# A change to a kernel

A Trainium2 kernel in raw Bass. Each change is traced through the code before it is run; then its result is given, and at the end why.

## The inputs

From the reference program:

~~~python
kernel_name = 'mk_gnn_ffn_d1_gnn_r8_cc42c7'
~~~

The reference program's inputs, by name, type and shape:

~~~text
x: float32 [6250, 256]
src: int32 [100000]
dst: int32 [100000]
L0_gnn_Wsrc: float32 [256, 256]
L0_gnn_bsrc: float32 [256]
L0_gnn_Wdst: float32 [256, 256]
L0_gnn_bdst: float32 [256]
L0_gnn_Wval: float32 [256, 256]
L0_gnn_bval: float32 [256]
L0_gnn_attn: float32 [1, 8, 32]
L0_ffn_gate_w: float32 [256, 16]
L0_ffn_gate_b: float32 [16]
L0_ffn_w1: float32 [16, 256, 512]
L0_ffn_b1: float32 [16, 512]
L0_ffn_w2: float32 [16, 512, 256]
L0_ffn_b2: float32 [16, 256]
L0_ffn_gamma: float32 [256]
L0_ffn_beta: float32 [256]
~~~

## The kernel

This version passes the check below. Parts that the changes do not touch are left out, as marked.

~~~python
from contextlib import ExitStack
import concourse.bass as bass
from concourse import mybir
F32 = mybir.dt.float32
BF16 = mybir.dt.bfloat16
I32 = mybir.dt.int32
U32 = mybir.dt.uint32
ALU = mybir.AluOpType
ACT = mybir.ActivationFunctionType
AX = mybir.AxisListType
P = 128
BIG = 1e38
EPS = 1e-5
def build_gnn_moe(nc, x, src, dst, Wsrc, bsrc, Wdst, bdst, Wval, bval, attn,
                  gate_w, gate_b, w1, b1, w2, b2, gamma, beta, out):
    N, D = x.shape
    E = src.shape[0]
    H = attn.shape[1]
    FH = D // H
    NE, _, F = w1.shape
    KB = D // P
    FB = F // P
    NT = -(-N // P)
    LAST = N - (NT - 1) * P
    J = 4
    R = 4
    COLS = -(-E // (P * R * J)) * R * J
    GROUPS = COLS // J
    REC = D + 2 * H
    ACC = D + H
    M1 = J + 1
# ... lines 32 to 37 stand in the diff
        def sb(name, shape, dt=F32):
            return ctx.enter_context(nc.sbuf_tensor(name, shape, dt))
        def sem(name):
            return ctx.enter_context(nc.semaphore(name))
# ... lines 42 to 47 left out
        expert_in = dram("expert_in", [MT * P, D])
        expert_out = dram("expert_out", [MT * P, D])
        node_x = sb("node_x", [P, NT, D])
        node_h = sb("node_h", [P, NT, D])
# ... lines 52 to 59 left out
        def part(at, *shape):
            n = 1
            for d in shape:
                n *= d
            v = arena[:, at:at + n]
            return v if len(shape) == 1 else v.rearrange("p (a b) -> p a b", a=shape[0])
# ... lines 66 to 79 left out
        ident = sb("ident", [P, P])
# ... lines 81 to 85 left out
        stats = sb("stats", [P, NT, 6])
        mv = sb("mv", [P, NT, 2])
        rstd = sb("rstd", [P, NT])
        sd = sb("sd", [P, NT])
# ... lines 90 to 99 left out
        top_w = sb("top_w", [P, 2, NT])
        slot = sb("slot", [P, S2], I32)
        tile_expert = sb("tile_expert", [P, MT], I32)
        b1_of = sb("b1_of", [P, FB, MT])
        epsc = sb("epsc", [P, 1])
        psum = ctx.enter_context(nc.psum_tensor("psum", [P, 8 * 512], F32))
        bank = [psum[:, 512 * k:512 * (k + 1)] for k in range(8)]
# ... lines 107 to 110 left out
        sv0f, sv1f, fd0f, fd1f, thf, msgf, rec0f, rec1f = (
            part(at, n) for at, n in ((0, 3584), (3584, 3584), (7168, 1792), (8960, 1792), (10752, 1792),
                                      (12544, 1848), (14392, 1904), (16296, 1904)))
        wT = sv0f[:, 0:KB * 3 * D].rearrange("p (k o) -> p k o", k=KB)
        w_raw = sv0f[:, KB * 3 * D:2 * KB * 3 * D].rearrange("p (m k) -> p m k", k=D)
# ... lines 116 to 132 left out
        node_rec = [sv0f[:, 0:TB * REC].rearrange("p (a b) -> p a b", a=TB),
                    sv1f[:, 0:TB * REC].rearrange("p (a b) -> p a b", a=TB)]
        node_car = [rec0f.rearrange("p (a b) -> p a b", a=TB), rec1f.rearrange("p (a b) -> p a b", a=TB)]
        u_sb = fd0f.rearrange("p (a b) -> p a b", a=TB)
        u_th = thf.rearrange("p (a b) -> p a b", a=TB)
        moves = sv0f[:, 1904:2016].rearrange("p (a b) -> p a b", a=TB)
        moved = sv0f[:, 2016:2128].rearrange("p (a b) -> p a b", a=TB)
        nmax = sv0f[:, 2128:2184].rearrange("p (a b) -> p a b", a=TB)
        nden = sv0f[:, 2184:2240].rearrange("p (a b) -> p a b", a=TB)
        yT_ps = psum[:, 0:TB * D]
        yT = fd1f
        W = NE * S2
        chosen = fd0f[:, 0:W].rearrange("p (e s) -> p e s", e=NE)
        taken = fd1f[:, 0:W]
        running = thf[:, 0:W]
        place = sv0f[:, 0:W]
        restart = sv0f[:, W:2 * W]
        chosen_bf = rec0f[:, 0:W // 2].bitcast(BF16)
        logits = sv1f[:, 1904:1904 + NT * NE].rearrange("p (t e) -> p t e", t=NT)
# ... lines 152 to 154 left out
        gate_w_sb = msgf[:, 1000:1000 + KB * NE].rearrange("p (k e) -> p k e", k=KB)
        gate_b_sb = msgf[:, 1032:1048]
        ends = msgf[:, 1050:1050 + 5 * NE].rearrange("p (k e) -> p k e", k=5)
        tile_of = msgf[:, 1140:1140 + MT]
        e_hot = msgf[0:NE, 1260:1260 + MT]
        b1_sb = rec0f[0:NE, 784:784 + F]
        b2_sb = rec0f[0:NE, 1296:1296 + D]
# ... lines 162 to 181 stand in the diff
        zeros_stored = sem("zeros_stored")
        w_turned = sem("w_turned")
        w_kept = sem("w_kept")
        var_ready = sem("var_ready")
        sd_ready = sem("sd_ready")
# ... lines 187 to 221 left out
        ffn_loaded = sem("ffn_loaded")
# ... lines 223 to 234 left out
        tile_sums_kept = sem("tile_sums_kept")
        ranks = sem("ranks")
        slot_ready = sem("slot_ready")
# ... lines 238 to 244 stand in the diff
        tok_turned = sem("tok_turned")
        tokT_ready = sem("tokT_ready")
        hidden = sem("hidden")
        hidT_ready = sem("hidT_ready")
# ... lines 249 to 263 stand in the diff
        attn_masked = sem("attn_masked")
        z_ready = sem("z_ready")
        silu_ready = sem("silu_ready")
# ... lines 267 to 272 left out
        msg_used = sem("msg_used")
        rec_ready = sem("rec_ready")
        rec_stored = [sem(f"rec_stored{b}") for b in range(2)]
# ... lines 276 to 290 stand in the diff
            for c in range(NBATCH + 1):
                for part_of_norm, tiles in ((0, range(0, 2)), (1, range(2, 5)), (2, range(5, 7))):
                    if c < NBATCH:
                        yield "norm", part_of_norm, c
                    if c:
# ... lines 296 to 308 stand in the diff
                if tail and g:
                    tail(g - 1, g - 1, g - 1)
            with eng.Fori(1, GROUPS // R) as i:
                for b in range(R):
                    head(i * R + b, b, R + b)
                    if tail:
                        tail(i * R + (b - 1) if b else (i - 1) * R + (R - 1), (b - 1) % R, R + b - 1)
            if tail:
# ... lines 317 to 337 stand in the diff
            sp.wait_ge(edges_padded, 2)
            full = E // COLS
            for arr, t in ((src, src_all), (dst, dst_all)):
                for a, z in ((0, 112), (112, full)):
                    sp.dma_start(t[a:z, 0:COLS], arr[a * COLS:z * COLS].rearrange("(p j) -> p j", j=COLS)).then_inc(edges_loaded, 16)
                sp.dma_start(t[full:full + 1, 0:E - full * COLS],
                             arr[full * COLS:E].rearrange("(p j) -> p j", p=1)).then_inc(edges_loaded, 16)
            sp.wait_ge(zeros_made, 1)
            zw = MT * D // 19
            sp.dma_start(expert_in.rearrange("(p r) d -> p (r d)", p=P).rearrange("p (a b) -> p a b", b=zw),
                         thf[:, 0:zw].unsqueeze(1).to_broadcast([P, 19, zw])).then_inc(zeros_stored, 16)
            def store_tile(t, s, least):
                sp.wait_ge(stage_ready, t + 1)
                sp.dma_start(sv_table[bass.ds(t * P, P), :], stage[s][:, 0:2 * D]).then_inc(stage_stored[s], 16)
                sp.dma_start(d_table[bass.ds(t * P, P), :], stage[s][:, 2 * D:3 * D]).then_inc(stage_stored[s], 16)
            node_tiles(sp, store_tile)
            rv = records.rearrange("(p j) r -> p j r", p=P)
            def store_group(g, b, least):
                sp.wait_ge(side_ready, g + 1)
                sp.wait_ge(rec_ready, g + 1)
                sp.dma_start(rv[:, bass.ds(g * J, J), :], rec[b % 2]).then_inc(rec_stored[b % 2], 16)
# ... lines 359 to 365 left out
            sp.dma_start(gate_b_sb, gate_b.rearrange("(a e) -> a e", a=1).to_broadcast([P, NE])).then_inc(gate_loaded, 16)
            sp.wait_ge(x2_ready, NBATCH)
            sp.dma_start(gamma_sb, gamma.rearrange("(a e) -> a e", a=1).to_broadcast([P, D])).then_inc(ffn_loaded, 16)
            sp.dma_start(beta_sb, beta.rearrange("(a e) -> a e", a=1).to_broadcast([P, D])).then_inc(ffn_loaded, 16)
# ... lines 370 to 376 stand in the diff
                sp.dma_start(tok[b], expert_in[bass.ds(i * P, P), :]).then_inc(tok_loaded[b], 16)
            def store_eout(i, b):
# ... lines 379 to 396 stand in the diff
            for c in range(NBATCH):
# ... lines 398 to 408 stand in the diff
            pool.memset(src_all[:, COLS - 352:], 0).then_inc(edges_padded, 1)
            pool.memset(dst_all[:, COLS - 352:], N).then_inc(edges_padded, 1)
            pool.memset(thf, 0.0).then_inc(zeros_made, 1)
            pool.memset(ident[:, :], 0.0).then_inc(consts_made, 1)
            pool.iota(iota_f[:, :], pattern=[[1, P]], base=0, channel_multiplier=0,
                      allow_small_or_imprecise_dtypes=True).then_inc(consts_made, 1)
            pool.iota(iota_p[:, :], pattern=[[1, 1]], base=0, channel_multiplier=1,
                      allow_small_or_imprecise_dtypes=True).then_inc(consts_made, 1)
            pool.memset(epsc[:, :], EPS).then_inc(consts_made, 1)
            pool.memset(upper[:, :], 1.0).then_inc(consts_made, 1)
            pool.memset(ones[:, :], 1.0).then_inc(consts_made, 1)
            pool.memset(head_of[:, :], 1.0).then_inc(consts_made, 1)
# ... lines 421 to 428 left out
            pool.wait_ge(consts_made, 7)
            pool.affine_select(out=upper[:, :], in_=upper[:, :], compare_op=ALU.is_ge, fill=0.0,
                               base=0, pattern=[[1, P]], channel_multiplier=-1).then_inc(consts_made, 1)
            pool.affine_select(out=head_of[:, :], in_=head_of[:, :], compare_op=ALU.is_ge, fill=0.0,
                               base=0, pattern=[[1, D]], channel_multiplier=-FH).then_inc(consts_made, 1)
            pool.wait_ge(consts_made, 9)
            pool.affine_select(out=head_of[:, :], in_=head_of[:, :], compare_op=ALU.is_ge, fill=0.0,
                               base=FH - 1, pattern=[[-1, D]], channel_multiplier=FH).then_inc(consts_made, 1)
            pool.affine_select(out=ident[:, :], in_=ident[:, :], compare_op=ALU.not_equal, fill=1.0,
                               base=0, pattern=[[-1, P]], channel_multiplier=1).then_inc(consts_made, 1)
            pool.wait_ge(stage_stored[0], 16 * 2 * ((NT + 1) // 2))
            pool.wait_ge(stage_stored[1], 16 * 2 * (NT // 2))
            def gather_group(g, b, least):
                pool.wait_ge(idx_ready, g + 1)
                pool.sem_inc(gathers_issued, 1)
                for j in range(J):
                    pool.indirect_dma_start(sv[b][:, j, :], None, sv_table,
                                            bass.IndirectOffsetOnAxis(idx_src[b][:, j:j + 1], 0)).then_inc(gathered[b], 16)
                    pool.indirect_dma_start(fd[b][:, j, :], None, d_table,
                                            bass.IndirectOffsetOnAxis(idx_dst[b][:, j:j + 1], 0)).then_inc(gathered[b], 16)
# ... lines 449 to 453 left out
            for c in range(NBATCH):
# ... lines 455 to 457 left out
                for k in range(TB):
                    t = c * TB + k
                    pool.indirect_dma_start(node_rec[b][:, k, :], None, records,
                                            bass.IndirectOffsetOnAxis(idx_last[:, t:t + 1], 0)).then_inc(node_gathered[b], 16)
                    pool.indirect_dma_start(node_car[b][:, k, :], None, lane_tails,
# ... lines 463 to 477 stand in the diff
                        pool.indirect_dma_start(got[b][h][:, k, :], None, expert_out,
                                                bass.IndirectOffsetOnAxis(slot[:, s:s + 1], 0)).then_inc(out_gathered[b], 16)
# ... lines 480 to 486 stand in the diff
                        ins = pe.transpose(bank[2 * m + k][:, o * P:(o + 1) * P],
                                           w_raw[:, 2 * m + o, k * P:(k + 1) * P], ident[:, :])
                    ins.then_inc(w_turned, 1)
            pe.wait_ge(w_kept, 6)
            def turn_tile(t, s, least):
                if least >= 2:
                    pe.wait_ge(hT_ready, t - 1)
                pe.wait_ge(row_ready, t + 1)
                for k in range(KB):
                    ins = pe.transpose(bank[s][:, k * P:(k + 1) * P], h_row[s][:, k * P:(k + 1) * P], ident[:, :])
                ins.then_inc(h_turned, 1)
            def project_tile(t, s, least):
                pe.wait_ge(hT_ready, t + 1)
                if least >= 2:
                    pe.wait_ge(stage_ready, t - 1)
                for k in range(KB):
                    pe.matmul(bank[2 + 2 * s][:, :], hT[s][:, k, :], wT[:, k, 0:2 * D], start=(k == 0), stop=(k == KB - 1))
                for k in range(KB):
                    ins = pe.matmul(bank[3 + 2 * s][:, 0:D], hT[s][:, k, :], wT[:, k, 2 * D:3 * D],
# ... lines 506 to 508 left out
            def turn_group(g, b, least):
                q = b % 2
                if least >= 2:
# ... lines 512 to 542 left out
            tail = rec[1][:, J - 1, :]
# ... lines 544 to 557 left out
            pe.transpose(bank[4][:, ACC:REC], lane_max, ident[0:H, 0:H]).then_inc(tails_back, 1)
            pe.wait_ge(gate_loaded, 32)
            for c in range(NBATCH):
# ... lines 561 to 563 left out
                for t in range(TB):
                    for k in range(KB):
                        ins = pe.transpose(yT_ps[:, t * D + k * P:t * D + (k + 1) * P],
                                           node_h[:, c * TB + t, k * P:(k + 1) * P], ident[:, :])
# ... lines 568 to 571 left out
                for t in range(TB):
                    for k in range(KB):
                        ins = pe.matmul(bank[5][:, t * NE:(t + 1) * NE], yT[:, t * D + k * P:t * D + (k + 1) * P],
# ... lines 575 to 585 left out
            pe.wait_ge(ffn_loaded, 16 * 4)
            pe.wait_ge(e_hot_ready, 1)
            for k in range(FB):
# ... lines 589 to 594 stand in the diff
                pe.wait_ge(tok_loaded[b], half16(i, b))
                for k in range(KB):
                    ins = pe.transpose(bank[b][:, k * P:(k + 1) * P], tok[b][:, k * P:(k + 1) * P], ident[:, :])
                ins.then_inc(tok_turned, 1)
            def half16(i, b):
                return (i - b) * 8 + 16
            def first_layer(i, b, again):
                pe.wait_ge(tokT_ready, i + 1)
                pe.wait_ge(w1_loaded[b], half16(i, b))
                if again:
                    pe.wait_ge(hidT_ready, i - 1)
                for f in range(FB):
                    for k in range(KB):
                        ins = pe.matmul(bank[2 + b][:, f * P:(f + 1) * P], w1_sb[b][:, k, f * P:(f + 1) * P],
                                        tokT[b][:, k, :], start=(k == 0), stop=(k == KB - 1))
                ins.then_inc(hidden, 1)
            def second_layer(i, b, again):
                pe.wait_ge(hidT_ready, i + 1)
                pe.wait_ge(w2_loaded[b], half16(i, b))
                if again:
                    pe.wait_ge(eout_ready, i - 1)
                for f in range(FB):
                    ins = pe.matmul(bank[4 + b][:, 0:D], hidT[b][:, f, :], w2_sb[b][:, f, :],
# ... lines 618 to 656 stand in the diff
                    act.wait_ge(h_turned, t - 1)
                act.wait_ge(h_normed, t + 1)
                act.copy(h_row[s], node_h[:, t, :]).then_inc(row_ready, 1)
            def keep_hT(t):
                s = t % 2
                if t >= 2:
                    act.wait_ge(projected, t - 1)
                act.wait_ge(h_turned, t + 1)
                act.copy(hT[s].rearrange("p k c -> p (k c)"), bank[s][:, 0:2 * P]).then_inc(hT_ready, 1)
            roots = 0
            for kind, piece, at in first_pass():
                if kind == "norm" and piece > 0:
                    roots += 1
# ... lines 670 to 675 stand in the diff
                        keep_hT(at - 1)
            keep_hT(NT - 1)
            def tanh_group(g, b, least):
                q = b % 2
                if least >= 2:
# ... lines 681 to 683 left out
            def exp_group(g, b, least):
                q = b % 2
                if least >= 2:
# ... lines 687 to 689 left out
                act.copy(rec[q][:, :, ACC:REC].rearrange("p j h -> p h j"), smax[:, :, 1:M1]).then_inc(side_ready, 1)
# ... lines 691 to 693 left out
            for c in range(NBATCH + 1):
                if c < NBATCH:
# ... lines 696 to 699 left out
                if c:
                    tiles = slice((c - 1) * TB, c * TB)
                    act.wait_ge(y_var_ready, c)
                    act.activation(sd[:, tiles], mv[:, tiles, 1], ACT.Sqrt, bias=epsc[:, 0:1]).then_inc(y_sd_ready, 1)
                    act.wait_ge(y_turned, c)
                    if c > 1:
                        act.wait_ge(gated, c - 1)
                    act.copy(yT, yT_ps).then_inc(yT_ready, 1)
# ... lines 708 to 741 stand in the diff
            def link(ins):
                n0[0] += 1
                ins.then_inc(p0, 1)
                dve.wait_ge(p0, n0[0])
            def tile_stats(v, tiles):
                for t in tiles:
                    ins = dve.bn_stats(stats[:, t, :], v[:, t, :])
                link(ins)
                for t in tiles:
                    ins = dve.bn_aggr(mv[:, t, :], stats[:, t, :])
                ins.then_inc(var_ready, 1)
            def normalize(v, to, tiles, roots):
                dve.wait_ge(sd_ready, roots)
                link(dve.reciprocal(rstd[:, tiles.start:tiles.stop], sd[:, tiles.start:tiles.stop]))
                for t in tiles:
                    ins = dve.tensor_scalar(to[:, t, :], v[:, t, :], mv[:, t, 0:1], rstd[:, t:t + 1],
                                            ALU.subtract, ALU.mult)
# ... lines 759 to 767 left out
            def edge_flags():
# ... lines 769 to 773 left out
                link(dve.tensor_single_scalar(low_i, dst_all[:, 0:COLS], P - 1, op=ALU.bitwise_and))
                link(dve.tensor_copy(dst_low[:, :], low_i))
                link(dve.tensor_single_scalar(low_i, dst_all[:, 0:COLS], 7, op=ALU.arith_shift_right))
# ... lines 777 to 783 stand in the diff
                link(dve.memset(seg_mask[:, :], -BIG))
                link(dve.memset(smax[:, :, :], 0.0))
                link(dve.memset(rec[1], 0.0))
                dve.wait_ge(prev_loaded, 16)
                dve.tensor_tensor(nflag[:, 1, 0:1], dst_all[:, 0:1], prev_dst[:, :], ALU.is_equal)
                link(dve.tensor_reduce(nflag[:, 2, 0:1], same[:, 1:COLS], AX.X, ALU.min))
                link(dve.tensor_tensor(chain[:, :], nflag[:, 1, 0:1], nflag[:, 2, 0:1], ALU.mult))
# ... lines 791 to 797 stand in the diff
                if piece == 0:
                    dve.wait_ge(x_loaded[at], 16 if at < NBATCH - 1 else 32)
                    tile_stats(node_x, tiles)
                elif piece == 1:
                    link(normalize(node_x, node_h, tiles, 2 * at + 1))
# ... lines 803 to 809 stand in the diff
            for b in range(R):
                link(dve.tensor_copy(idx_src[b][:, :], src_all[:, b * J:(b + 1) * J]))
                dve.tensor_copy(idx_dst[b][:, :], dst_all[:, b * J:(b + 1) * J]).then_inc(idx_ready, 1)
            dve.wait_ge(idx_ready, R)
            def silu_group(g, b, least):
                q = b % 2
                dve.wait_ge(tanh_ready, g + 1)
                dve.scalar_tensor_tensor(out=th[q], in0=th[q], scalar=1.0, in1=zT[q],
                                         op0=ALU.add, op1=ALU.mult).then_inc(silu_ready, 1)
            STEPS = 10 + J - 1
            def sum_group(g, b, least):
# ... lines 821 to 828 left out
                def cols(v, at, n):
                    return v[:, bass.ds(at, n)]
                mark(dve.tensor_scalar(seg_mask[:, 0:H * M1].rearrange("p (h j) -> p h j", h=H)[:, :, 1:M1],
                                       cols(same, col, J).unsqueeze(1).to_broadcast([P, H, J]),
                                       BIG, -BIG, ALU.mult, ALU.add))
# ... lines 834 to 848 left out
                dve.tensor_tensor(diff[:, :, :], score[:, :, :], smax[:, :, :], ALU.subtract).then_inc(diff_ready, 1)
# ... lines 850 to 892 left out
            deg, cum, tot, incl, start, last, lane, has = (nflag[:, k, :] for k in range(8))
# ... lines 894 to 913 left out
            dve.tensor_copy(idx_last[:, :], last).then_inc(node_idx_ready, 1)
# ... lines 915 to 928 left out
            dve.tensor_tensor(lane_exp[:, P:2 * P], lane_exp[:, P:2 * P], chainT[0:H, :], ALU.mult).then_inc(lane_factors, 1)
# ... lines 930 to 945 left out
            def link2(ins):
                k0[0] += 1
                ins.then_inc(p2, 1)
                dve.wait_ge(p2, k0[0])
            def join(c):
                b = c % 2
                own, before = node_rec[b], node_car[b]
# ... lines 953 to 955 left out
                dve.tensor_tensor(moves[:, :, H:2 * H], before[:, :, ACC:REC], nmax, ALU.subtract).then_inc(moves_ready, 1)
# ... lines 957 to 968 left out
                dve.tensor_tensor(u_sb, own[:, :, 0:D], before[:, :, 0:D], ALU.add).then_inc(node_used, 1)
                dve.wait_ge(node_used, c + 1)
                dve.tensor_tensor(u_sb, u_sb, node_h[:, c * TB:(c + 1) * TB, :], ALU.add).then_inc(u_ready, 1)
            def residual(c):
# ... lines 973 to 975 left out
                dve.scalar_tensor_tensor(out=v, in0=u_th, scalar=0.5, in1=v, op0=ALU.mult, op1=ALU.add).then_inc(x2_ready, 1)
# ... lines 977 to 990 left out
            def top_two(c):
                dve.wait_ge(gated, c + 1)
                tiles = range(c * TB, (c + 1) * TB)
                dve.tensor_tensor(logits[:, c * TB:(c + 1) * TB, :],
                                  bank[5][:, 0:TB * NE].rearrange("p (t e) -> p t e", t=TB),
                                  gate_b_sb.unsqueeze(1).to_broadcast([P, TB, NE]), ALU.add).then_inc(logits_ready, 1)
# ... lines 997 to 1016 left out
            dve.tensor_tensor(top_w[:, 1, :], top8[:, :, 1], top8[:, :, 0], ALU.subtract).then_inc(gap_ready, 1)
# ... lines 1018 to 1048 left out
            link2(dve.tensor_tensor(running, running, taken, ALU.subtract))
# ... lines 1050 to 1052 left out
            link2(ins)
            place3 = place.rearrange("p (e s) -> p e s", e=NE)
            link2(dve.tensor_tensor(place3, place3, base.unsqueeze(2).to_broadcast([P, NE, S2]), ALU.add))
            link2(dve.tensor_tensor(place3, place3, chosen, ALU.mult))
            link2(dve.tensor_reduce(taken[:, 0:S2], place3.rearrange("p e s -> p s e"), AX.X, ALU.add))
            dve.tensor_copy(slot[:, :], taken[:, 0:S2]).then_inc(slot_ready, 1)
            dve.wait_ge(slot_ready, 1)
            ended = restart[:, 0:MT * 8]
            link2(dve.memset(tile_of, 0.0))
            for k in range(2):
                e3 = restart[:, 0:MT * 8].rearrange("p (i e) -> p i e", e=8)
                link2(dve.tensor_tensor(e3, iota_f[:, 0:MT].unsqueeze(2).to_broadcast([P, MT, 8]),
                                        upto[:, 8 * k:8 * k + 8].unsqueeze(1).to_broadcast([P, MT, 8]), ALU.is_ge))
                link2(dve.tensor_reduce(taken[:, 200:200 + MT], e3, AX.X, ALU.add))
                link2(dve.tensor_tensor(tile_of, tile_of, taken[:, 200:200 + MT], ALU.add))
            link2(dve.tensor_scalar(tile_of, tile_of, float(NE - 1), None, ALU.min))
            link2(dve.tensor_copy(tile_expert[:, :], tile_of))
            dve.tensor_scalar(e_hot, tile_of[0:NE, :], iota_p[0:NE, 0:1], None, ALU.is_equal).then_inc(e_hot_ready, 1)
            c3 = fd1f[:, 0:NT * NE].rearrange("p (e t) -> p e t", e=NE)
            c4 = fd1f[:, NT * NE:2 * NT * NE].rearrange("p (e t) -> p e t", e=NE)
            for k, v in enumerate((c3, c4)):
                link2(dve.tensor_tensor(v, chosen[:, :, k * NT:(k + 1) * NT],
                                        top_w[:, k, :].unsqueeze(1).to_broadcast([P, NE, NT]), ALU.mult))
# ... lines 1076 to 1117 stand in the diff
          "w2": "L0_ffn_w2", "b2": "L0_ffn_b2", "gamma": "L0_ffn_gamma", "beta": "L0_ffn_beta"}
def kernel(**inputs):
    import numpy as _np
# ... lines 1121 to 1133 left out
~~~

## The check

Each version is built for the chip and then run in the instruction-level simulator with its race detector on. The run must end, and the outputs must be finite and agree with the reference within bounds. A version can fail by a data race, a semaphore race, a deadlock, NaN or inf, wrong values, a read of memory that it has not written, or a refusal by the build. The simulator fills memory that was never written with NaN and refuses most reads of bytes that still belong to an earlier tile. The race detector takes semaphore waits and drains, with what follows from them, as order. Queue order serves between TensorE's matmuls and transposes, except in the row-tile case below; on another engine it does not order a compute instruction's write after an earlier compute instruction's read, whatever the distance. It also counts as data races, when nothing orders them, two engines on one PSUM bank and 32-partition quadrant, reads included; two matmuls from different row tiles of one tiling mode into one bank and quadrant; and two Pool instructions in which different Q7 cores both read or both write the same 16 partitions, the cores being counted from each operand's start partition. A wait on an engine's compute instruction covers its earlier compute instructions. Most reads of SBUF or PSUM bytes last written under another tensor's name are refused, padding included.

## Change 1, to the kernel above

~~~diff
--- before.py
+++ after.py
@@ -32,6 +32,7 @@
     TB = 7
     NBATCH = NT // TB
     S2 = 2 * NT
+    GR = 3
     MT = 2 * (-(-(2 * NT * P + NE * (P - 1)) // (2 * P)))
     assert NT == TB * NBATCH and (NT - 3) % 2 == 0 and GROUPS % R == 0 and D == 256 and F == 512
     with ExitStack() as ctx:
@@ -162,20 +163,23 @@
         share = rec1f[:, 0:NT * NE].rearrange("p (t e) -> p t e", t=NT)
         gamma_sb = rec1f[:, 784:784 + D]
         beta_sb = rec1f[:, 1040:1040 + D]
-        share_t = rec1f[0:NE, 1296:1296 + 2 * P].rearrange("p (s c) -> p s c", s=2)
+        share_t = fd1f[0:NE, 0:TB * P]
+        b2_ps = psum[:, 1024:1024 + TB * D]
         w1_sb = [sv0f[:, 1024 * b:1024 * b + 1024].rearrange("p (k f) -> p k f", k=KB) for b in range(2)]
         w2_sb = [sv1f[:, 1024 * b:1024 * b + 1024].rearrange("p (k f) -> p k f", k=FB) for b in range(2)]
         tok = [sv0f[:, 2048 + 256 * b:2304 + 256 * b] for b in range(2)]
         tokT = [sv0f[:, 2560 + 256 * b:2816 + 256 * b].rearrange("p (k c) -> p k c", k=KB) for b in range(2)]
         hidT = [sv1f[:, 2048 + 512 * b:2560 + 512 * b].rearrange("p (k c) -> p k c", k=FB) for b in range(2)]
         eout = [thf[:, 256 * b:256 * b + 256] for b in range(2)]
-        got = [[(sv0f, sv1f)[b][:, 1792 * k:1792 * (k + 1)].rearrange("p (t d) -> p t d", t=TB)
-                for k in range(2)] for b in range(2)]
+        fdf = part(7168, 3584)
+        got = [[(sv0f, sv1f, fdf)[b][:, 1792 * k:1792 * (k + 1)].rearrange("p (t d) -> p t d", t=TB)
+                for k in range(2)] for b in range(GR)]
         block = ctx.enter_context(nc.Block())
         x_loaded = [sem(f"x_loaded{c}") for c in range(NBATCH)]
         x_padded = sem("x_padded")
         edges_padded = sem("edges_padded")
         edges_loaded = sem("edges_loaded")
+        weights_loaded = sem("weights_loaded")
         consts_loaded = sem("consts_loaded")
         consts_made = sem("consts_made")
         zeros_made = sem("zeros_made")
@@ -238,7 +242,7 @@
         e_hot_ready = sem("e_hot_ready")
         b1_turned = sem("b1_turned")
         routing_done = sem("routing_done")
-        tokens_sent = sem("tokens_sent")
+        tokens_sent = [sem(f"tokens_sent{c}") for c in range(NBATCH)]
         tok_loaded = [sem(f"tok_loaded{b}") for b in range(2)]
         w1_loaded = [sem(f"w1_loaded{b}") for b in range(2)]
         w2_loaded = [sem(f"w2_loaded{b}") for b in range(2)]
@@ -249,15 +253,15 @@
         expert_done = sem("expert_done")
         eout_ready = sem("eout_ready")
         eout_stored = [sem(f"eout_stored{b}") for b in range(2)]
-        out_gathered = [sem(f"out_gathered{b}") for b in range(2)]
-        got_used = sem("got_used")
+        out_gathered = [sem(f"out_gathered{b}") for b in range(GR)]
         share_turned = sem("share_turned")
         share_kept = sem("share_kept")
         b2_ready = sem("b2_ready")
         y_var = sem("y_var")
         y_sd = sem("y_sd")
+        base_ready = sem("base_ready")
         out_ready = sem("out_ready")
-        out_stored = [sem(f"out_stored{b}") for b in range(2)]
+        out_stored = [sem(f"out_stored{b}") for b in range(GR)]
         p2 = sem("p2_vector_done")
         gathers_issued = sem("gathers_issued")
         gathered = [sem(f"gathered{b}") for b in range(R)]
@@ -276,15 +280,17 @@
         hot_ready = sem("hot_ready")
         hot_used = sem("hot_used")
         def node_tiles(eng, head, tail=None):
-            for t in range(3):
+            first, steps = 7, 6
+            for t in range(first):
                 head(t, t % 2, t)
                 if tail and t:
                     tail(t - 1, (t - 1) % 2, t - 1)
-            with eng.Fori(0, (NT - 3) // 2) as i:
-                for k in range(3, 5):
-                    head(i * 2 + k, k % 2, k)
+            assert (NT - first) % steps == 0
+            with eng.Fori(0, (NT - first) // steps) as i:
+                for k in range(first, first + steps):
+                    head(i * steps + k, k % 2, k)
                     if tail:
-                        tail(i * 2 + (k - 1), (k - 1) % 2, k - 1)
+                        tail(i * steps + (k - 1), (k - 1) % 2, k - 1)
             if tail:
                 tail(NT - 1, (NT - 1) % 2, NT - 1)
         def first_pass():
@@ -296,13 +302,15 @@
                         for k in tiles:
                             yield "tile", None, (c - 1) * TB + k
         def expert_tiles(eng, step):
-            for i in range(2):
-                step(i, i, False, False)
-            with eng.Fori(1, MT // 2 - 1) as p:
-                for b in range(2):
-                    step(p * 2 + b, b, True, False)
-            for i in (MT - 2, MT - 1):
-                step(i, i % 2, True, i == MT - 1)
+            first, steps, rest = 4, 6, 2
+            for i in range(first):
+                step(i, i % 2, i, False)
+            assert (MT - first - rest) % steps == 0
+            with eng.Fori(0, (MT - first - rest) // steps) as p:
+                for k in range(first, first + steps):
+                    step(p * steps + k, k % 2, k, False)
+            for i in range(MT - rest, MT):
+                step(i, i % 2, i, i == MT - 1)
         def edge_groups(eng, head, tail=None):
             for g in range(R):
                 head(g, g, g)
@@ -317,21 +325,25 @@
                 tail(GROUPS - 1, R - 1, GROUPS - 1)
         @block.sync
         def _(sp):
-            for m, Wm in enumerate((Wsrc, Wval, Wdst)):
-                sp.dma_start(w_raw[:, 2 * m:2 * m + 2, :],
-                             Wm.rearrange("(o p) k -> p o k", p=P)).then_inc(consts_loaded, 16)
-            sp.wait_ge(x_padded, 1)
-            for c in range(NBATCH):
+            def load_x(c):
                 full = min(TB, (N - c * TB * P) // P)
                 sp.dma_start(node_x[:, c * TB:c * TB + full, :],
                              x[c * TB * P:(c * TB + full) * P, :].rearrange("(t p) d -> p t d", p=P)).then_inc(x_loaded[c], 16)
                 if full < TB:
+                    sp.wait_ge(x_padded, 1)
                     sp.dma_start(node_x[0:LAST, NT - 1, :], x[(NT - 1) * P:N, :]).then_inc(x_loaded[c], 16)
+            load_x(0)
+            for m, Wm in enumerate((Wsrc, Wval, Wdst)):
+                sp.dma_start(w_raw[:, 2 * m:2 * m + 2, :],
+                             Wm.rearrange("(o p) k -> p o k", p=P)).then_inc(weights_loaded, 16)
+            load_x(1)
             for m, bb in enumerate((bsrc, bval, bdst)):
                 sp.dma_start(bias3[:, m * D:(m + 1) * D],
                              bb.rearrange("(a d) -> a d", a=1).to_broadcast([P, D])).then_inc(consts_loaded, 16)
             sp.dma_start(attn_col[:, :], attn.rearrange("a h f -> (a h f)").rearrange("(k p) -> p k", p=P),
                          allow_slow_non_contiguous=True).then_inc(consts_loaded, 16)
+            for c in range(2, NBATCH):
+                load_x(c)
             sp.wait_ge(prev_set, 1)
             sp.dma_start(prev_dst[1:P, :], dst[0:(P - 1) * COLS].rearrange("(p j) -> p j", j=COLS)[:, COLS - 1:COLS],
                          allow_slow_non_contiguous=True).then_inc(prev_loaded, 16)
@@ -370,7 +382,8 @@
             sp.dma_start(b1_sb, b1).then_inc(ffn_loaded, 16)
             sp.dma_start(b2_sb, b2).then_inc(ffn_loaded, 16)
             sp.wait_ge(routing_done, 1)
-            sp.wait_ge(tokens_sent, 16 * S2)
+            for c in range(NBATCH):
+                sp.wait_ge(tokens_sent[c], 16 * 2 * TB)
             def load_tok(i, b, again):
                 if again:
                     sp.wait_ge(tok_turned, i - 1)
@@ -379,18 +392,29 @@
                 sp.wait_ge(eout_ready, i + 1)
                 sp.dma_start(expert_out[bass.ds(i * P, P), :], eout[b]).then_inc(eout_stored[b], 16)
             load_tok(0, 0, False)
-            def load_expert(i, b, again, last):
+            def load_expert(i, b, least, last):
                 if not last:
-                    load_tok(i + 1, 1 - b, again or (b == 1))
+                    load_tok(i + 1, 1 - b, least >= 1)
                 e = sp.value_load(tile_expert[0:1, bass.ds(i, 1)], min_val=0, max_val=NE - 1)
-                if again:
-                    sp.wait_ge(hidden, i - 1)
-                sp.dma_start(w1_sb[b].unsqueeze(1), w1[bass.ds(e, 1), :, :].rearrange("a (k p) f -> p a k f", p=P)).then_inc(w1_loaded[b], 16)
-                if again:
-                    sp.wait_ge(expert_done, i - 1)
-                sp.dma_start(w2_sb[b].unsqueeze(1), w2[bass.ds(e, 1), :, :].rearrange("a (k p) f -> p a k f", p=P)).then_inc(w2_loaded[b], 16)
-                if again:
+                def load_weights():
+                    if least >= 2:
+                        sp.wait_ge(hidden, i - 1)
+                    sp.dma_start(w1_sb[b].unsqueeze(1), w1[bass.ds(e, 1), :, :].rearrange("a (k p) f -> p a k f", p=P)).then_inc(w1_loaded[b], 16)
+                    if least >= 2:
+                        sp.wait_ge(expert_done, i - 1)
+                    sp.dma_start(w2_sb[b].unsqueeze(1), w2[bass.ds(e, 1), :, :].rearrange("a (k p) f -> p a k f", p=P)).then_inc(w2_loaded[b], 16)
+                if least >= 2:
+                    before = sp.value_load(tile_expert[0:1, bass.ds(i - 2, 1)], min_val=0, max_val=NE - 1)
+                    with sp.If(e != before):
+                        load_weights()
+                    with sp.Else():
+                        sp.wait_ge(hidden, i - 1)
+                        sp.sem_inc(w1_loaded[b], 16)
+                        sp.wait_ge(expert_done, i - 1)
+                        sp.sem_inc(w2_loaded[b], 16)
                     store_eout(i - 2, b)
+                else:
+                    load_weights()
             expert_tiles(sp, load_expert)
             store_eout(MT - 2, 0)
             store_eout(MT - 1, 1)
@@ -398,11 +422,12 @@
                 sp.wait_ge(out_ready, c + 1)
                 full = min(TB, (N - c * TB * P) // P)
                 sp.dma_start(out[c * TB * P:(c * TB + full) * P, :].rearrange("(t p) d -> p t d", p=P),
-                             got[c % 2][0][:, 0:full, :]).then_inc(out_stored[c % 2], 16)
+                             got[c % GR][0][:, 0:full, :]).then_inc(out_stored[c % GR], 16)
                 if full < TB:
-                    sp.dma_start(out[(NT - 1) * P:N, :], got[c % 2][0][0:LAST, full, :]).then_inc(out_stored[c % 2], 16)
-            sp.wait_ge(out_stored[0], 16 * ((NBATCH + 1) // 2 + 1))
-            sp.wait_ge(out_stored[1], 16 * (NBATCH // 2))
+                    sp.dma_start(out[(NT - 1) * P:N, :], got[c % GR][0][0:LAST, full, :]).then_inc(out_stored[c % GR], 16)
+            for b in range(GR):
+                stores = len(range(b, NBATCH, GR)) + ((NBATCH - 1) % GR == b)
+                sp.wait_ge(out_stored[b], 16 * stores)
         @block.gpsimd
         def _(pool):
             pool.memset(node_x[:, NT - 1, :], 0.0).then_inc(x_padded, 1)
@@ -463,15 +488,16 @@
                                             bass.IndirectOffsetOnAxis(idx_tail[:, t:t + 1], 0)).then_inc(node_gathered[b], 16)
             pool.wait_ge(slot_ready, 1)
             pool.wait_ge(zeros_stored, 16)
-            for s in range(S2):
-                pool.indirect_dma_start(expert_in, bass.IndirectOffsetOnAxis(slot[:, s:s + 1], 0),
-                                        node_h[:, s % NT, :], None).then_inc(tokens_sent, 16)
+            for t in range(NT):
+                for s in (t, NT + t):
+                    pool.indirect_dma_start(expert_in, bass.IndirectOffsetOnAxis(slot[:, s:s + 1], 0),
+                                            node_h[:, t, :], None).then_inc(tokens_sent[t // TB], 16)
             for b in range(2):
                 pool.wait_ge(eout_stored[b], 16 * (MT // 2))
             for c in range(NBATCH):
-                b = c % 2
-                if c >= 2:
-                    pool.wait_ge(out_stored[b], 16 * (c // 2))
+                b = c % GR
+                if c >= GR:
+                    pool.wait_ge(out_stored[b], 16 * (c // GR))
                 for k in range(TB):
                     for h in range(2):
                         s = h * NT + c * TB + k
@@ -480,7 +506,7 @@
         @block.tensor
         def _(pe):
             pe.wait_ge(consts_made, 11)
-            pe.wait_ge(consts_loaded, 16 * 7)
+            pe.wait_ge(weights_loaded, 16 * 3)
             for m in range(3):
                 for k in range(KB):
                     for o in range(2):
@@ -589,6 +615,19 @@
                 ins = pe.matmul(bank[0][:, k * MT:(k + 1) * MT], b1_sb[:, k * P:(k + 1) * P], e_hot, start=True, stop=True)
             ins.then_inc(b1_turned, 1)
             pe.wait_ge(routing_done, 1)
+            for c in range(NBATCH):
+                if c:
+                    pe.wait_ge(share_kept, c)
+                for k in range(TB):
+                    ins = pe.transpose(psum[0:NE, k * P:(k + 1) * P], share[:, c * TB + k, :], ident[:, :])
+                ins.then_inc(share_turned, 1)
+                pe.wait_ge(share_kept, c + 1)
+                if c:
+                    pe.wait_ge(base_ready, c)
+                for k in range(TB):
+                    ins = pe.matmul(b2_ps[:, k * D:(k + 1) * D], share_t[:, k * P:(k + 1) * P], b2_sb, start=True, stop=True)
+                ins.then_inc(b2_ready, 1)
+            pe.wait_ge(base_ready, NBATCH)
             def turn(i, b, again):
                 if again:
                     pe.wait_ge(tokT_ready, i - 1)
@@ -618,39 +657,21 @@
                                     start=(f == 0), stop=(f == FB - 1))
                 ins.then_inc(expert_done, 1)
             turn(0, 0, False)
-            def expert_step(i, b, again, last):
+            def expert_step(i, b, least, last):
                 if not last:
-                    turn(i + 1, 1 - b, again or b == 1)
-                first_layer(i, b, again)
-                if again or b == 1:
-                    second_layer(i - 1, 1 - b, PREV_AGAIN[0])
-            PREV_AGAIN = [False]
-            expert_step(0, 0, False, False)
-            expert_step(1, 1, False, False)
-            expert_step(2, 0, True, False)
-            PREV_AGAIN[0] = True
-            expert_step(3, 1, True, False)
-            with pe.Fori(2, MT // 2 - 1) as p:
-                for b in range(2):
-                    expert_step(p * 2 + b, b, True, False)
-            expert_step(MT - 2, 0, True, False)
-            expert_step(MT - 1, 1, True, True)
+                    turn(i + 1, 1 - b, least >= 1)
+                first_layer(i, b, least >= 2)
+                if least >= 1:
+                    second_layer(i - 1, 1 - b, least >= 3)
+            expert_tiles(pe, expert_step)
             second_layer(MT - 1, 1, True)
-            for t in range(NT):
-                s = t % 2
-                if t >= 2:
-                    pe.wait_ge(share_kept, t - 1)
-                pe.transpose(bank[s][0:NE, 0:P], share[:, t, :], ident[:, :]).then_inc(share_turned, 1)
-                pe.wait_ge(share_kept, t + 1)
-                if t >= 2:
-                    pe.wait_ge(got_used, t - 1)
-                pe.matmul(bank[2 + s][:, 0:D], share_t[:, s, :], b2_sb, start=True, stop=True).then_inc(b2_ready, 1)
         @block.scalar
         def _(act):
-            for n in range(6):
-                m, k = n // 2, n % 2
-                act.wait_ge(w_turned, n + 1)
-                act.copy(wT[:, k, m * D:(m + 1) * D], bank[n][:, 0:D]).then_inc(w_kept, 1)
+            def keep_weights():
+                for n in range(6):
+                    m, k = n // 2, n % 2
+                    act.wait_ge(w_turned, n + 1)
+                    act.copy(wT[:, k, m * D:(m + 1) * D], bank[n][:, 0:D]).then_inc(w_kept, 1)
             def keep_row(t):
                 s = t % 2
                 if t >= 2:
@@ -670,6 +691,8 @@
                     act.wait_ge(var_ready, roots)
                     tiles = slice(at * TB, (at + 1) * TB)
                     act.activation(sd[:, tiles], mv[:, tiles, 1], ACT.Sqrt, bias=epsc[:, 0:1]).then_inc(sd_ready, 1)
+                    if roots == 2:
+                        keep_weights()
                 elif kind == "tile":
                     keep_row(at)
                     if at:
@@ -708,34 +731,32 @@
             act.wait_ge(gap_ready, 1)
             act.activation(top_w[:, 1, :], top_w[:, 1, :], ACT.Exp).then_inc(gap_exp, 1)
             act.wait_ge(routing_done, 1)
+            for c in range(NBATCH):
+                if c:
+                    act.wait_ge(b2_ready, c)
+                act.wait_ge(share_turned, c + 1)
+                act.copy(share_t, psum[0:NE, 0:TB * P]).then_inc(share_kept, 1)
             def keep_tokT(i, b, again):
                 if again:
                     act.wait_ge(hidden, i - 1)
                 act.wait_ge(tok_turned, i + 1)
                 act.copy(tokT[b].rearrange("p k c -> p (k c)"), bank[b][:, 0:2 * P]).then_inc(tokT_ready, 1)
             keep_tokT(0, 0, False)
-            def act_step(i, b, again, last):
+            def act_step(i, b, least, last):
                 if not last:
-                    keep_tokT(i + 1, 1 - b, again or b == 1)
+                    keep_tokT(i + 1, 1 - b, least >= 1)
                 act.wait_ge(hidden, i + 1)
-                if again:
+                if least >= 2:
                     act.wait_ge(expert_done, i - 1)
                 for f in range(FB):
                     ins = act.activation(hidT[b][:, f, :], bank[2 + b][:, f * P:(f + 1) * P], ACT.Relu,
                                          bias=b1_of[:, f, bass.ds(i, 1)])
                 ins.then_inc(hidT_ready, 1)
             expert_tiles(act, act_step)
-            for t in range(NT):
-                s = t % 2
-                if t >= 2:
-                    act.wait_ge(b2_ready, t - 1)
-                act.wait_ge(share_turned, t + 1)
-                act.copy(share_t[:, s, :], bank[s][0:NE, 0:P]).then_inc(share_kept, 1)
-                if t % TB == TB - 1:
-                    c = t // TB
-                    act.wait_ge(y_var, c + 1)
-                    act.activation(sd[:, c * TB:(c + 1) * TB], mv[:, c * TB:(c + 1) * TB, 1], ACT.Sqrt,
-                                   bias=epsc[:, 0:1]).then_inc(y_sd, 1)
+            for c in range(NBATCH):
+                act.wait_ge(y_var, c + 1)
+                act.activation(sd[:, c * TB:(c + 1) * TB], mv[:, c * TB:(c + 1) * TB, 1], ACT.Sqrt,
+                               bias=epsc[:, 0:1]).then_inc(y_sd, 1)
         @block.vector
         def _(dve):
             n0 = [0]
@@ -777,7 +798,7 @@
                 link(dve.tensor_copy(dst_high[:, :], low_i))
                 dve.wait_ge(consts_made, 11)
                 link(dve.tensor_copy(iota_bf[:, :], iota_f[:, :]))
-                dve.wait_ge(consts_loaded, 16 * 7)
+                dve.wait_ge(consts_loaded, 16 * 4)
                 dve.wait_ge(attn_masked, 3)
                 link(dve.tensor_tensor(attn_head[:, :, :], attn_head[:, :, :],
                                        attn_col[:, :].unsqueeze(2).to_broadcast([P, KB, H]), ALU.mult))
@@ -791,7 +812,7 @@
             for kind, piece, at in first_pass():
                 if kind == "tile":
                     if at == 0:
-                        dve.wait_ge(consts_loaded, 16 * 7)
+                        dve.wait_ge(consts_loaded, 16 * 4)
                     add_bias(at)
                     continue
                 tiles = range(at * TB, (at + 1) * TB)
@@ -803,7 +824,7 @@
                     tile_stats(node_h, tiles)
                 else:
                     normalize(node_h, node_h, tiles, 2 * at + 2).then_inc(h_normed, TB)
-                if (piece, at) == (2, 0):
+                if (piece, at) == (2, 3):
                     edge_flags()
             dve.wait_ge(stage_stored[0], 16 * 2 * ((NT + 1) // 2))
             dve.wait_ge(stage_stored[1], 16 * 2 * (NT // 2))
@@ -1076,42 +1097,53 @@
             link2(dve.tensor_tensor(share.rearrange("p t e -> p e t"), c3, c4, ALU.add))
             dve.wait_ge(b1_turned, 1)
             dve.tensor_copy(b1_of[:, :, :].rearrange("p k i -> p (k i)"), bank[0][:, 0:FB * MT]).then_inc(routing_done, 1)
-            def keep_eout(i, b, again, last):
+            dve.wait_ge(ffn_loaded, 16 * 4)
+            link2(dve.tensor_tensor(node_x[:, :, :], node_x[:, :, :],
+                                    beta_sb.unsqueeze(1).to_broadcast([P, NT, D]), ALU.add))
+            for c in range(NBATCH):
+                dve.wait_ge(b2_ready, c + 1)
+                dve.wait_ge(tokens_sent[c], 16 * 2 * TB)
+                v = node_h[:, c * TB:(c + 1) * TB, :]
+                dve.tensor_tensor(v, v, b2_ps.rearrange("p (t d) -> p t d", t=TB), ALU.add).then_inc(base_ready, 1)
+            dve.wait_ge(base_ready, NBATCH)
+            def keep_eout(i, b, least, last):
                 dve.wait_ge(expert_done, i + 1)
-                if again:
+                if least >= 2:
                     dve.wait_ge(eout_stored[b], (i - b) * 8)
                 dve.tensor_copy(eout[b], bank[4 + b][:, 0:D]).then_inc(eout_ready, 1)
             expert_tiles(dve, keep_eout)
-            dve.wait_ge(ffn_loaded, 16 * 4)
-            for c in range(NBATCH):
-                b = c % 2
-                g0, g1 = got[b]
-                dve.wait_ge(out_gathered[b], 16 * 2 * TB * (c // 2 + 1))
-                for k in range(TB):
-                    t = c * TB + k
-                    dve.scalar_tensor_tensor(out=g1[:, k, :], in0=g1[:, k, :], scalar=top_w[:, 1, t:t + 1],
-                                             in1=node_h[:, t, :], op0=ALU.mult, op1=ALU.add)
-                    dve.wait_ge(b2_ready, t + 1)
-                    dve.scalar_tensor_tensor(out=g0[:, k, :], in0=g0[:, k, :], scalar=top_w[:, 0, t:t + 1],
-                                             in1=bank[2 + t % 2][:, 0:D], op0=ALU.mult, op1=ALU.add).then_inc(got_used, 1)
-                dve.wait_ge(got_used, (c + 1) * TB)
-                link2(dve.tensor_tensor(g0, g0, g1, ALU.add))
-                for k in range(TB):
-                    ins = dve.bn_stats(stats[:, c * TB + k, :], g0[:, k, :])
-                link2(ins)
-                for k in range(TB):
-                    ins = dve.bn_aggr(mv[:, c * TB + k, :], stats[:, c * TB + k, :])
-                ins.then_inc(y_var, 1)
-                dve.wait_ge(y_sd, c + 1)
-                link2(dve.reciprocal(rstd[:, c * TB:(c + 1) * TB], sd[:, c * TB:(c + 1) * TB]))
-                for k in range(TB):
-                    t = c * TB + k
-                    ins = dve.tensor_scalar(g0[:, k, :], g0[:, k, :], mv[:, t, 0:1], rstd[:, t:t + 1],
-                                            ALU.subtract, ALU.mult)
-                link2(ins)
-                link2(dve.tensor_tensor(g0, g0, gamma_sb.unsqueeze(1).to_broadcast([P, TB, D]), ALU.mult))
-                link2(dve.tensor_tensor(g0, g0, beta_sb.unsqueeze(1).to_broadcast([P, TB, D]), ALU.add))
-                dve.tensor_tensor(g0, g0, node_x[:, c * TB:(c + 1) * TB, :], ALU.add).then_inc(out_ready, 1)
+            for c in range(NBATCH + 1):
+                if c < NBATCH:
+                    g0, g1 = got[c % GR]
+                    tiles = range(c * TB, (c + 1) * TB)
+                    dve.wait_ge(out_gathered[c % GR], 16 * 2 * TB * (c // GR + 1))
+                    for k, t in enumerate(tiles):
+                        ins = dve.scalar_tensor_tensor(out=g1[:, k, :], in0=g1[:, k, :], scalar=top_w[:, 1, t:t + 1],
+                                                       in1=node_h[:, t, :], op0=ALU.mult, op1=ALU.add)
+                    link2(ins)
+                    for k, t in enumerate(tiles):
+                        ins = dve.scalar_tensor_tensor(out=g0[:, k, :], in0=g0[:, k, :], scalar=top_w[:, 0, t:t + 1],
+                                                       in1=g1[:, k, :], op0=ALU.mult, op1=ALU.add)
+                    link2(ins)
+                    for k, t in enumerate(tiles):
+                        ins = dve.bn_stats(stats[:, t, :], g0[:, k, :])
+                    link2(ins)
+                    for t in tiles:
+                        ins = dve.bn_aggr(mv[:, t, :], stats[:, t, :])
+                    ins.then_inc(y_var, 1)
+                if c:
+                    g0 = got[(c - 1) % GR][0]
+                    tiles = range((c - 1) * TB, c * TB)
+                    dve.wait_ge(y_sd, c)
+                    link2(dve.reciprocal(rstd[:, tiles.start:tiles.stop], sd[:, tiles.start:tiles.stop]))
+                    for k, t in enumerate(tiles):
+                        ins = dve.scalar_tensor_tensor(out=g0[:, k, :], in0=g0[:, k, :], scalar=mv[:, t, 0:1],
+                                                       in1=gamma_sb, op0=ALU.subtract, op1=ALU.mult)
+                    link2(ins)
+                    for k, t in enumerate(tiles):
+                        ins = dve.scalar_tensor_tensor(out=g0[:, k, :], in0=g0[:, k, :], scalar=rstd[:, t:t + 1],
+                                                       in1=node_x[:, t, :], op0=ALU.mult, op1=ALU.add)
+                    ins.then_inc(out_ready, 1)
 _NAMES = {"x": "x", "src": "src", "dst": "dst", "Wsrc": "L0_gnn_Wsrc", "bsrc": "L0_gnn_bsrc", "Wdst": "L0_gnn_Wdst",
           "bdst": "L0_gnn_bdst", "Wval": "L0_gnn_Wval", "bval": "L0_gnn_bval", "attn": "L0_gnn_attn",
           "gate_w": "L0_ffn_gate_w", "gate_b": "L0_ffn_gate_b", "w1": "L0_ffn_w1", "b1": "L0_ffn_b1",
~~~

### Trace

1. Hunks in order.
- `GR = 3`.
- `share_t` moves to `fd1f[0:NE, 0:TB*P]`. `b2_ps` is PSUM columns 1024 to 2815. `got` gets a third pair in `fdf`.
- Semaphores: `weights_loaded`, `tokens_sent[c]` and `base_ready` are added, `out_gathered` and `out_stored` become triples, and `got_used` goes.
- `node_tiles` and `expert_tiles` are unrolled by 6.
- SP: the x, weight and bias loads are reordered. Expert weight loads are skipped under `sp.If(e != before)`. Output stores rotate over three buffers.
- Pool: the scatter is reordered and the gather rotates by 3.
- PE: it waits `weights_loaded`, the share/b2 phase moves before the experts, and the expert steps use `least`.
- ACT: `keep_weights` moves, and so do the share copies.
- DVE: `consts_loaded` waits drop to 64, `edge_flags` moves to (2, 3), beta and b2 are folded in early, and the final loop is pipelined.

2. Constants. `moves` holds TB*2H = 112 columns, so H = 8. `gate_b_sb` has 16 columns, so NE = 16. `share` ends at 784 = NT*16, so NT = 49 and NBATCH = 7. MT = 2*ceil((12544+2032)/256) = 114, and `zw` = 114*256/19 = 1536 agrees. The new asserts give (49-7)%6 = 0 and (114-4-2)%6 = 0, and both hold.

3. `node_tiles`. Static t = 0..6. The loop has 7 trips: trip 0 does 7..12, trip 3 does 25..30, trip 6 does 43..48. Parity k%2 matches because the step is even. The tail at k=7 is tile 6, slot 0, and the last tail is 48. Every tile occurs once.

4. Start-up loads. Weights now count on `weights_loaded`, three increments, and PE waits 48. `consts_loaded` gets three biases and `attn_col`, which is 64, matching both printed DVE waits. Could the last x tile race the pad memset? `sp.wait_ge(x_padded, 1)` precedes the `node_x[0:LAST, NT - 1, :]` load, and the other batch-6 load covers tiles 42..47 only. DVE waits 32 for batch 6, so the memset is ordered too.

5. `keep_weights` at `roots == 2`. ACT signals `sd_ready` 2 first, then waits `w_turned`, which PE reaches with only loads and constants behind it. `keep_row(0)` comes later in `first_pass`. PE does not touch banks 0 to 5 again before `pe.wait_ge(w_kept, 6)`. No cycle forms.

6. `edge_flags` at (2, 3). By then tiles are being projected. Could it overwrite a staging buffer? Its `memset(rec[1], 0.0)`, `seg_mask` and `smax` results had to survive the whole first pass when made at (2, 0), so they should not be first-pass scratch. The place of `low_i` and of `stage` is in left-out lines, so that overlap cannot be decided here. Its loads `prev_loaded` and the edges are issued by SP before any `store_tile`, so the later position adds no wait cycle.

7. Share phase, c=0. PE transposes seven [128,16] blocks to columns 0..895, banks 0 and 1, after `routing_done`, which follows DVE's read of bank 0. ACT copies to `share_t`. That area held `taken`, `c3` and `c4`, whose last reader is linked before `routing_done`. PE then writes seven 256-column products at 1024+256k. Each stays inside one of banks 2..5, none accumulates, and all row tiles start at row 0.
c=1: transposes wait `share_kept` 1, ACT's overwrite of `share_t` waits `b2_ready` 1, and matmuls wait `base_ready` 1, so DVE has left banks 2..5. c=6 has the same form with 6. PE then waits `base_ready` 7 before expert banks are used. The matmul operands both start at partition 0 with K = 16.

8. DVE base add. It overwrites `node_h`, which the scatter reads. Each batch has 7 tiles times 2 DMAs on `tokens_sent[c]`, i.e. 224, and DVE waits `16 * 2 * TB` = 224, the full count. The Trainium skill's DMA page says only the full count proves completion, and no partial wait exists here. Pool's scatter waits only `slot_ready` and `zeros_stored`, so there is no cycle. The add has one PSUM input, as the PSUM page allows for VectorE.

9. Beta fold. `link2` on `node_x += beta` follows `ffn_loaded` 64. The final value is (y-mean)*gamma*rstd + node_x + beta, equal to the old expression. The b2 term moves from g0's addend into `node_h`, also equal.

10. Expert steps. PE: i=0 does turn(1) without a wait and no second layer; i=1 does second(0); i=2 does second(1) without `again`; i=3 does second(2) with it (`least >= 3`). This matches the removed `PREV_AGAIN` sequence. The loop gives 4..111 over 18 trips, then 112 and 113. `turn` waits begin from i=1 as before.

11. The weight skip. The slot holds expert `before` from i-2, so when the ids agree its contents are right; tok, tokT and hidT lie above column 2048. Could `sp.sem_inc(w1_loaded[b], 16)` meet an earlier wait? At i=2, `hidden >= 1` means first_layer(0) finished, and that waited `w1_loaded[0] >= 16`. The increment makes 32, awaited by i=2. For w2, `expert_done >= i-1` plays the same part. Mixed DMA and SP increments are therefore never pending together. The If branch retains both overwrite waits. `store_eout(i - 2, b)` stands outside the branch, so each slot gets 57 stores and pool's 16*57 is met. Both waits were already on SP in this order, so the Else adds no deadlock. Register use of the 22 value loads on SP is a builder matter that the Trainium skill does not settle.

12. Third `got` pair. `fdf` is 7168..10751, exactly fd0f and fd1f, inside one arena. `share_t` there is last read by PE before `base_ready` 7. The gather waits all `eout_stored`, which follow `eout_ready`, after `base_ready`. sv0f and sv1f readers are likewise finished.

13. Rotation. Gather c=3 waits `out_stored[0] >= 16` and c=6 waits 32. DVE finishes c-3 in its iteration c-2, before needing gather c. Final counts: buffer 0 has stores 0, 3, 6 plus the remainder, 64; buffers 1 and 2 have 32. The double store at c=6 has no intermediate wait.

14. Final DVE loop. g1 write, `link2`, g0 write reading g1, `link2`, bn_stats, `link2`, bn_aggr with `y_var`. Batch c-1 then waits `y_sd` c, which ACT gives after `y_var` c. rstd and the gamma step are each linked. `out_ready` is on the last instruction and covers the seven. At c=7 only the second half runs. ACT's seven square roots match.

15. Forecast. No printed line shows a fault. The riskiest new access is the in-place add to `node_h` beside the scatter, closed by `dve.wait_ge(tokens_sent[c], 16 * 2 * TB)`; next is the reused expert slot, closed by the `hidden` and `expert_done` waits. What remains is the unseen scratch of `edge_flags` and the builder's handling of `sp.If`. A pass is expected.

Verdict before the run: it passes the check (chance of passing: 80 in 100).

### Result

The version failed with a data race.

~~~text
RaceCondition: Single-core race (core 0)
READ(epsc) without proper synchronization with prior op WRITE(epsc) which is Pool instruction #13, but this READ is only synchronized with Pool instructions through #4.
Prior Instruction I-846 :  PL Memset out=[dt.float32@epsc_set:[[1, 128], [1, 1]]] mode=Const constant=925353388  update:S[consts_made]++1
Current Instruction I-3134 : ACT Activation wait:S[var_ready]>=1 out=[dt.float32@sd_set:[[49, 128], [1, 7]]] in=[dt.float32@mv_set+1:[[98, 128], [2, 7]], dt.float32@epsc_set:[[1, 128], [1, 1]], 1, 0] func=ActivationFunctionType.Sqrt  update:S[sd_ready]++1
~~~

## Trying a fix

The message sets ACT's first Sqrt, which reads `epsc` as bias after `var_ready` reaches 1, against Pool's memset of `epsc`, Pool instruction 13; the read is ordered only after Pool instruction 4. Before the change, ACT first waited for `w_turned` six times, and PE reached those increments only after `pe.wait_ge(consts_made, 11)`, so the memset was covered. The change puts those waits in `keep_weights`, called after the Sqrt at `roots == 2`; two Sqrts now precede it. `var_ready` comes from DVE, which has waited only for x by then. ACT needs its own wait on `consts_made`. The printed increments total 11, the count PE and DVE use. One wait before the loop covers both early Sqrts; later ones follow in ACT's stream, and `keep_weights` stays where the change put it.

~~~diff
--- before.py
+++ after.py
@@ -686,4 +686,5 @@
                 act.copy(hT[s].rearrange("p k c -> p (k c)"), bank[s][:, 0:2 * P]).then_inc(hT_ready, 1)
             roots = 0
+            act.wait_ge(consts_made, 11)
             for kind, piece, at in first_pass():
                 if kind == "norm" and piece > 0:
~~~

With `consts_made` at 11 the fourth increment, on the `epsc` memset, has completed, so every Sqrt on ACT is ordered after it. Pool reaches 11 without an ACT result in any printed line, and PE already waits for the same count before ACT can pass `w_turned`, so no new cycle is expected. The remaining risk is a hidden second fault, chiefly the left-out scratch of `edge_flags` or the `sp.If` branches. Chance of passing: 80 in 100.

The patched version passed the check.

The run confirms that a `consts_made` wait before ACT's first pass removes the race and that nothing else fails the check; the patched version was not run on a chip. The patch cures the fault but adds more order than needed: `epsc` gives the fourth increment, so 4 is enough by count. Waiting for 11 also orders the first square root after Pool's seven later increments, which its operands do not need.

## Why change 1 failed

The deciding rule is the check's: only waits, drains and what follows from them order two engines. The Trainium skill's architecture page likewise calls unsynchronized access to the same memory a real hazard.

Before the change, the protection was inherited: ACT's waits for PE's transposes carried PE's own wait for Pool's constants, ahead of any square root. A chip could read `epsc` before it is written; whether timing would expose it was not run.

The trace in hindsight. Step 5 is where the trace failed. It examined the move at `roots == 2` for a cycle and for reuse of banks 0 to 5, and closed with "No cycle forms." It even named the constants behind `w_turned`, but never listed what the moved waits had protected in the instructions they used to precede.

The activation directly above the new call names `epsc` as its bias, and that line is printed. Asking what still orders that operand in the first square root would have shown the gap.

Step 4 followed the reordered loads for `x_padded` and the wait totals, but not the ACT read that they release through `var_ready`. Step 15's "No printed line shows a fault" is false. The counts in steps 3, 10, 11 and 13 hold on recounting.

To carry over. When a block with waits is moved later on an engine, list each instruction it used to precede and check that every operand, constants such as an activation's bias included, is still ordered after its writer without the inherited wait.
